# A change to a kernel

A Trainium2 kernel in raw Bass. Each change is traced through the code before it is run; then its result is given, and at the end why.

## The inputs

From the reference program:

~~~python
kernel_name = 'mk_decoder_preln_d2_seqx_r4_6f22cf'
~~~

The reference program's inputs, by name, type and shape:

~~~text
x: float32 [2, 512, 512]
ctx_2048: float32 [2, 1024, 512]
L0_attn_W_in: float32 [2048, 512]
L0_attn_conv_w: float32 [1024, 1024]
L0_attn_W_x: float32 [160, 1024]
L0_attn_W_dt: float32 [1024, 128]
L0_attn_b_dt: float32 [1024]
L0_attn_D: float32 [1024]
L0_attn_W_out: float32 [512, 1024]
L0_xattn_wq: float32 [512, 512]
L0_xattn_bq: float32 [512]
L0_xattn_wkv: float32 [1024, 512]
L0_xattn_bkv: float32 [1024]
L0_xattn_wp: float32 [512, 512]
L0_xattn_bp: float32 [512]
L0_ffn_sw1: float32 [256, 512]
L0_ffn_swg: float32 [256, 512]
L0_ffn_sw2: float32 [512, 256]
L0_ffn_rw1: float32 [16, 256, 128]
L0_ffn_rwg: float32 [16, 256, 128]
L0_ffn_rw2: float32 [16, 128, 256]
L0_ffn_Wg: float32 [16, 512]
L0_ffn_Wdown: float32 [128, 512]
L0_ffn_Wup: float32 [512, 128]
L0_ffn_biases: float32 [16]
L1_attn_qkv_w: float32 [6144, 512]
L1_attn_out_w: float32 [512, 2048]
L1_attn_gate_w: float32 [2048, 512]
L1_attn_norm_w: float32 [2048]
L1_xattn_Wq: float32 [512, 512]
L1_xattn_Wg: float32 [512, 512]
L1_xattn_bg: float32 [512]
L1_xattn_Wkv: float32 [1024, 512]
L1_xattn_Wo: float32 [512, 512]
L1_ffn_gate_w: float32 [2048, 512]
L1_ffn_up_w: float32 [2048, 512]
L1_ffn_down_w: float32 [512, 2048]
~~~

## The kernel

This version passes the check below. Parts that the changes do not touch are left out, as marked.

~~~python
import numpy as np
import concourse.bass as bass
from concourse import mybir
F32 = mybir.dt.float32
BF16 = mybir.dt.bfloat16
U32 = mybir.dt.uint32
F32R = mybir.dt.float32r
ALU = mybir.AluOpType
ACT = mybir.ActivationFunctionType
AX = mybir.AxisListType
P = 128
TOK, DM = 1024, 512
TT, KD = TOK // P, DM // P
BANK = 512
# ... lines 15 to 30 left out
class Core:
# ... lines 32 to 45 left out
        self.ps = nc.alloc_psum_tensor("ps", [P, 8, BANK], F32)
        self.w_rows = nc.dram_tensor("w_rows", (16, TOK), F32, kind="Internal").ap()
        self.f_rows = nc.dram_tensor("f_rows", (len(FJOBS), P, KD, BANK), F32, kind="Internal").ap()
    def at(self, name, shape, dt, kb):
        off = self.base + int(kb * 1024)
        return self.nc.alloc_sbuf_tensor_at(name, shape, dt, offset=off)
# ... lines 52 to 213 left out
def mixer(c):
# ... lines 215 to 249 left out
    with nc.Block() as block:
# ... lines 251 to 293 left out
        def _(dve):
            for i, (_, src, dst) in enumerate(SPLITS):
# ... lines 296 to 326 left out
    with nc.Block() as block:
# ... lines 328 to 346 left out
        def _(pe):
            for j, (n, m) in enumerate(JOBS):
# ... lines 349 to 374 left out
        def _(act):
# ... lines 376 to 381 left out
            for j, (n, m) in enumerate(JOBS):
# ... lines 383 to 399 left out
        def _(dve):
            dve.wait_ge(in_d, 16)
            for j, (n, m) in enumerate(JOBS):
# ... lines 403 to 457 left out
def int8_rows(c, tag, src, ints, scale, n, start=None):
    nc, dve = c.nc, c.nc.vector
    step = c.sem(f"{tag}_step")
    inv = c.at(f"{tag}_inv", [P, n], F32, 50.5)
    nc.vector.tensor_reduce(scale[:], src[:], AX.X, ALU.max, apply_absolute_value=True).then_inc(step, 1)
    dve.wait_ge(step, 1)
    nc.vector.tensor_scalar(scale[:], scale[:], 1.0 / 127.0, 1e-8, ALU.mult, ALU.max).then_inc(step, 1)
    dve.wait_ge(step, 2)
    nc.vector.reciprocal(inv[:], scale[:]).then_inc(step, 1)
    dve.wait_ge(step, 3)
    for j in range(n):
        nc.vector.tensor_scalar(src[:, j, :], src[:, j, :], inv[:, j:j + 1], ROUND, ALU.mult, ALU.add).then_inc(step, 1)
    for j in range(n):
        dve.wait_ge(step, 4 + j)
        last = nc.vector.tensor_scalar(ints[:, j, :], src[:, j, :], -ROUND, None, ALU.add)
    return last
class TokenNorm:
    def __init__(self, c, tag):
        self.c = c
        self.stats_done, self.aggr_done, self.var_done, self.rstd_done, self.normed = (
            c.sem(f"{tag}_{n}") for n in ("stats_done", "aggr_done", "var_done", "rstd_done", "normed"))
        self.measured = self.groups = self.rooted = 0
    def measure_dve(self, dve, t):
        c, nc = self.c, self.c.nc
        self.measured += 1
        nc.vector.bn_stats(c.stats[:, t, :], c.x[:, t, :]).then_inc(self.stats_done, 1)
        dve.wait_ge(self.stats_done, self.measured)
        nc.vector.bn_aggr(c.mv[:, t, :], c.stats[:, t, :]).then_inc(self.aggr_done, 1)
    def variance_dve(self, dve, tiles):
        c = self.c
        dve.wait_ge(self.aggr_done, self.measured)
        c.nc.vector.tensor_scalar(c.var_eps[:, tiles], c.mv[:, tiles, 1], 1e-5, None, ALU.add).then_inc(self.var_done, 1)
    def root_pool(self, pool, tiles):
        c = self.c
        self.rooted += 1
        pool.wait_ge(self.var_done, self.rooted)
        c.nc.gpsimd.tensor_tensor(c.rstd[:, tiles], c.var_eps[:, tiles], c.neg_half[:, tiles], ALU.pow).then_inc(self.rstd_done, 1)
    def scale_dve(self, dve, t, group):
        c = self.c
        dve.wait_ge(self.rstd_done, group)
        c.nc.vector.tensor_scalar(c.xn[:, t, :], c.x[:, t, :], c.mv[:, t, 0:1], c.rstd[:, t:t + 1],
                                  ALU.subtract, ALU.mult).then_inc(self.normed, 1)
class AttentionStart:
    def __init__(self, c):
        self.wkT = c.at("b_wkT", [P, KD, DM], F32, 52)
        self.ctxT = c.at("b_ctxT_first", [P, 2, KD, CHUNK], F32, 60)
        self.wvT = c.at("b_wvT", [P, KD, DM], F32, 68)
        self.wk_parts = [c.at("b_wk_high", [P, KD, DM], F32R, 132), c.at("b_wk_low", [P, KD, DM], F32R, 140)]
        self.wv_parts = [c.at("b_wv_high", [P, KD, DM], F32R, 180), c.at("b_wv_low", [P, KD, DM], F32R, 188)]
        self.ctx_parts = [c.at("b_ctx_high_first", [P, 2, KD, CHUNK], F32R, 16),
                          c.at("b_ctx_low_first", [P, 2, KD, CHUNK], F32R, 24)]
        self.bv = c.at("b_bv", [P, DM], F32, 196)
        self.bq = c.at("b_bq", [P, KD], F32, 50.0625)
        self.bk = c.at("b_bk", [P, KD], F32, 50.125)
        self.sx = c.at("b_sx", [P, TT], F32, 50.1875)
        self.sx_inv = c.at("b_sx_inv", [P, TT], F32, 50.5)
def cross_attention(c):
    nc, start = c.nc, c.start
    H, DH, KEYS = 16, 32, 1024
    KT = KEYS // P
    KF = c.at("b_KF", [P, KD, CTX], F32, 52)
    V = c.at("b_V", [P, CTX // P, H, DH], F32, 84)
    wk_parts, wv_parts, bv, bq, bk, sx = start.wk_parts, start.wv_parts, start.bv, start.bq, start.bk, start.sx
    wq = c.at("b_wq", [P, KD, DM], F32, 100)
    wp = c.at("b_wp", [P, KD, DM], F32, 108)
    wqT = c.at("b_wqT", [P, KD, DM], BF16, 116)
    wq_int = c.at("b_wq_int", [P, KD, DM], BF16, 120)
    wp_int = c.at("b_wp_int", [P, KD, DM], BF16, 124)
    sx_row = c.at("b_sx_row", [P, TOK], F32, 128)
    xq = c.at("b_xq", [P, TT, DM], BF16, 148)
    xqF = c.at("b_xqF", [P, KD, TOK], BF16, 156)
    q_raw = c.at("b_q_raw", [P, 2, BANK], F32, 164)
    ctxT = c.at("b_ctxT", [P, 2, KD, CHUNK], F32, 168)
    ctx_parts = [c.at("b_ctx_high", [P, 2, KD, CHUNK], F32R, 32), c.at("b_ctx_low", [P, 2, KD, CHUNK], F32R, 40)]
    qF = c.at("b_qF", [P, KD, TOK], F32, 16)
    o = c.at("b_o", [P, TT, DM], F32, 32)
    bp = c.at("b_bp", [P, DM], F32, 46)
    kS = [c.at(f"b_kS{i}", [P, 4, KEYS], F32R, kb) for i, kb in enumerate((116, 132))]
    qS = [c.at(f"b_qS{i}", [P, 4, BANK], F32R, kb) for i, kb in enumerate((148, 168))]
    k_parts = c.at("b_k_parts", [P, 2, KEYS], F32R, 156)
# ... lines 538 to 543 stand in the diff
    nm_parts = c.at("b_nm_parts", [16, 2, 2, P], F32R, 204.75)
    nm = c.at("b_nm", [P, 2, 16], F32, 206.75)
    oinv = c.at("b_oinv", [P, 2, 4, 2], F32, 206.875)
    mark = c.at("b_mark", [1, 1], F32, 206.9375)
    last_max = c.at("b_last_max", [P, TT // 2], F32, 207)
    so_inv = c.at("b_so_inv", [P, TT], F32, 207.0625)
    oq = c.at("b_oq", [P, TT, DM], BF16, 84)
    oqF = c.at("b_oqF", [P, KD, TOK], BF16, 92)
    tmp = [c.at("b_tmp", [P, 2, DM], F32, 76), c.at("b_tmp_late", [P, 2, DM], F32, 128)]
    swq = c.at("b_swq", [P, KD], F32, 50.25)
    swp = c.at("b_swp", [P, KD], F32, 50.3125)
    so = c.at("b_so", [P, TT], F32, 50.375)
    NC = CTX // CHUNK
    PER = CHUNK // P
    in_wq, in_wp, in_bp = c.sem("b_in_wq"), c.sem("b_in_wp"), c.sem("b_in_bp")
    in_ctx = [c.sem(f"b_in_ctx{slot}") for slot in range(2)]
    ctx_high, ctx_low = c.sem("b_ctx_high"), c.sem("b_ctx_low")
    k_done, k_moved, v_done, v_moved = (c.sem(f"b_{n}") for n in ("k_done", "k_moved", "v_done", "v_moved"))
    x_max, x_scaled, x_rounded, x_int = (c.sem(f"b_{n}") for n in ("x_max", "x_scaled", "x_rounded", "x_int"))
    wq_ready, wp_ready = c.sem("b_wq_ready"), c.sem("b_wp_ready")
    turned, turned_act, turned_dve = c.sem("b_turned"), c.sem("b_turned_act"), c.sem("b_turned_dve")
    spread, spread_moved = c.sem("b_spread"), c.sem("b_spread_moved")
    scales_ready = c.sem("b_scales_ready")
    q_done, q_scaled, q_ready = c.sem("b_q_done"), c.sem("b_q_scaled"), c.sem("b_q_ready")
    first_norm = TokenNorm(c, "b_ln")
    SOURCES = ([(xq, xqF, t) for t in range(TT)] + [(wq_int, wqT, m) for m in range(KD)]
               + [(wp_int, wpT, m) for m in range(KD)])
    X_TURNS = TT + KD
    def turn_target(j):
        _, dst, m = SOURCES[j]
        return dst[:, :, m * P:(m + 1) * P]
    def turned_bank(j):
        return c.ps[:, j % 4, 0:BANK // 2].bitcast(BF16).rearrange("p (k t) -> p k t", k=KD)
    def context_parts(n):
        return [x[:, n % 2] for x in (start.ctx_parts if n < 2 else ctx_parts)]
    GROUPS = [(b, f) for b in range(2) for f in range(KD)]
    NG, QT = len(GROUPS), BANK // P
    UNITS = 4 * QT
    PAIRS = 2 * NG
# ... lines 583 to 589 stand in the diff
    split_done, split_low, v_ready = c.sem("b_split_done"), c.sem("b_split_low"), c.sem("b_v_ready")
    job_done, job_read = c.sem("b_job_done"), c.sem("b_job_read")
    nm_split, ones_set, vones_set = (c.sem(f"b_{n}") for n in ("nm_split", "ones_set", "vones_set"))
    st_done, exp_done, av_done = (c.sem(f"b_{n}") for n in ("st_done", "exp_done", "av_done"))
    o_moved, inv_done = c.sem("b_o_moved"), c.sem("b_inv_done")
    SLOTS = 2 * TURNS_PER * 2
    LEAD, TURN_AT = 6, 11
    JOBS, JOBS_AT = [("max", 0, u) for u in range(UNITS)] + [("turn", 0, 0)], []
    FIRST_JOBS = len(JOBS)
    def first_slot(g, u):
        return SLOTS * (g - 1) - LEAD + u if g > 1 else 3 + 10 * u // UNITS
    for slot in range(2 * NSS + 5):
        g, here = slot // SLOTS, len(JOBS)
        JOBS += [("max", gg, u) for gg in range(1, NG) for u in range(UNITS) if first_slot(gg, u) == slot]
        q = (slot - 3) // (2 * TURNS_PER) - 1
        if slot == 2 * (TURNS_PER * (q + 1) + 1) + 1 and 0 <= q < PAIRS:
            JOBS.append(("pair", q, 0))
        if g + 1 < NG and slot % SLOTS == (TURN_AT if g else 13):
            JOBS.append(("turn", g + 1, 0))
        if slot == 20:
            JOBS.append(("spread", 0, 0))
        if g == 4 and 11 <= slot % SLOTS < 15:
            JOBS.append(("oturn", slot % SLOTS - 11, 0))
        if slot in range(4 * SLOTS + 14, 4 * SLOTS + 22, 2):
            JOBS.append(("oproj", (slot - 4 * SLOTS - 14) // 2, 0))
        if g == 6 and 5 <= slot % SLOTS < 9:
            JOBS.append(("xturn", slot % SLOTS - 5, 0))
        JOBS_AT.append(range(here, len(JOBS)))
    LAST_PAIR = len(JOBS) - 1
    STEPS_AT = {4 * SLOTS + at: step for at, step in
                [(4 + t, ("maxima", t)) for t in range(4)] + [(8, ("scales", 0))] + [(9 + t, ("rounded", t)) for t in range(4)]
                + [(15 + 2 * t, ("residual", t)) for t in range(4)] + [(23 + t, ("stats", t)) for t in range(4)]
                + [(27, ("variance", 0))] + [(34 + t, ("normed", t)) for t in range(4)]
                + [(60 + t, ("most", 4 + t)) for t in range(4)]
                + [(24 + 2 * t - 4 * SLOTS, ("bias", t)) for t in range(TT)]}
    head = c.head = ExpertsHead(c)
    biased = c.sem("b_biased")
    o_max, o_scaled, o_rounded = c.sem("b_o_max"), c.sem("b_o_scaled"), c.sem("b_o_rounded")
    added, stats_done, aggr_done, var_done, rstd_done, normed = (
        c.sem(f"c_ln_{n}") for n in ("added", "stats_done", "aggr_done", "var_done", "rstd_done", "normed"))
    oturned, oturned_moved, out_done, out_scaled, xturned, x_moved = (
        c.sem(f"b_{n}") for n in ("oturned", "oturned_moved", "out_done", "out_scaled", "xturned", "x_moved"))
    def token_rows(t):
        return slice(t * P, (t + 1) * P)
    def as_bf16(bank):
        return c.ps[:, bank, 0:BANK // 2].bitcast(BF16).rearrange("p (k t) -> p k t", k=KD)
# ... lines 636 to 641 stand in the diff
            sp.dma_start(kS[s_][place * DH:(place + 1) * DH, h, :].bitcast(F32),
                         k_parts[rows, part, :].bitcast(F32)).then_inc(in_st[s_][h], 16)
        for place, part in enumerate((0, 1, 0)):
            sp.dma_start(qS[s_][place * DH:(place + 1) * DH, h, :].bitcast(F32),
                         q_parts[rows, part, :].bitcast(F32)).then_inc(in_st[s_][h], 16)
    def maxima_rows(sp, g):
        s_ = g % 2
        sp.wait_ge(nm_split, 2 * (g + 1))
        for part in range(2):
            for h in range(4):
                sp.dma_start(qS[s_][96 + part:97 + part, h, :].bitcast(F32),
                             nm_parts[h * QT:(h + 1) * QT, s_, part, :].bitcast(F32)).then_inc(in_rows[s_], 16)
    def maximum_pe(pe, j):
        _, g, u = JOBS[j]
        h, t, s_, banks = u // QT, u % QT, g % 2, 2 * (j % 2)
        if t == 0:
            pe.wait_ge(in_st[s_][h], 96 * (g // 2 + 1))
        for n in range(2):
            last = nc.tensor.matmul(c.ps[:, banks + n, :], qS[s_][0:96, h, t * P:(t + 1) * P],
                                    kS[s_][0:96, h, n * BANK:(n + 1) * BANK], start=True, stop=True)
        return last
    def turn_maxima_pe(pe, j):
        _, g, _ = JOBS[j]
        pe.wait_ge(job_read, JOBS.index(("max", g, UNITS - 1)) + 1)
        return nc.tensor.transpose(c.ps[0:16, 2 * (j % 2), 0:P], nm[:, g % 2, :], c.ident[:])
    def maximum_dve(j):
        _, g, u = JOBS[j]
        banks = 2 * (j % 2)
        nc.vector.tensor_reduce(nm[:, g % 2, u:u + 1], c.ps[:, banks:banks + 2, :], AX.XY, ALU.max,
                                negate=True).then_inc(job_read, 1)
    def turn_maxima_dve(dve, j):
        _, g, _ = JOBS[j]
        moved = c.ps[0:16, 2 * (j % 2), 0:P]
        if g >= 2:
            dve.wait_ge(in_rows[g % 2], 128 * (g // 2))
        nc.vector.tensor_copy(nm_parts[:, g % 2, 0, :], moved).then_inc(nm_split, 1)
        dve.wait_ge(nm_split, 2 * g + 1)
        nc.vector.tensor_tensor(nm_parts[:, g % 2, 1, :], moved, nm_parts[:, g % 2, 0, :].bitcast(F32),
                                ALU.subtract).then_inc(nm_split, 1)
        dve.wait_ge(nm_split, 2 * (g + 1))
        nc.vector.memset(mark[:], 0.0).then_inc(job_read, 1)
    def split_group(pool, g, part):
        b, f = GROUPS[g]
        k, q = KF[:, f, b * KEYS:(b + 1) * KEYS], qF[:, f, b * BANK:(b + 1) * BANK]
        if part == 0:
            for h in range(4):
                pool.wait_ge(in_st[(g - 1) % 2][h], 96 * ((g - 1) // 2 + 1))
        src, parts = ((k, k_parts), (q, q_parts))[part % 2]
        if part < 2:
            nc.gpsimd.tensor_copy(parts[:, 0, :], src).then_inc(split_done, 1)
        else:
            pool.wait_ge(split_done, 2 + 4 * (g - 1) + part - 1)
            nc.gpsimd.tensor_tensor(parts[:, 1, :], src, parts[:, 0, :].bitcast(F32), ALU.subtract).then_inc(split_done, 1)
    QJOBS = 2 * KD
    FIRST_AT = {n: list(range(lo, hi)) for n, lo, hi in ((4, 0, 2), (5, 2, 8), (6, 8, 14), (7, 14, 17))}
    with nc.Block() as block:
        @block.sync
        def _(sp):
            ctx = tiled(c.dram["ctxT"])
            def context(n):
                if n >= 4:
                    sp.wait_ge(ctx_low, n - 3)
                sp.dma_start(ctxT[:, n % 2], ctx[:, :, n * CHUNK:(n + 1) * CHUNK]).then_inc(in_ctx[n % 2], 16)
            context(2)
            sp.dma_start(wq[:], tiled(c.dram["b_wq"])).then_inc(in_wq, 16)
            context(3)
            sp.dma_start(wp[:], tiled(c.dram["b_wp"])).then_inc(in_wp, 16)
            context(4)
            context(5)
            context(6)
            sp.wait_ge(split_done, 2)
            sp.wait_ge(split_low, 2)
            sp.wait_ge(q_ready, QJOBS)
            sp.wait_ge(turned, len(SOURCES))
            for h in range(4):
                split_rows(sp, 0, h)
                if h == 1:
                    context(7)
            maxima_rows(sp, 0)
            sp.wait_ge(in_rows[0], 128)
        @block.tensor
        def _(pe):
# ... lines 724 to 788 left out
            for n in range(4, NC):
                units = [(keys, m) for m in range(KD)] + [(values, i) for i in range(PER)]
                jobs = list(FIRST_AT[n])
                for at, (product, i) in enumerate(units):
# ... lines 793 to 796 left out
        def _(act):
# ... lines 798 to 833 left out
            nc.scalar.activation(k_parts[:, 0, :], KF[:, 0, 0:KEYS], ACT.Copy).then_inc(split_done, 1)
            nc.scalar.activation(q_parts[:, 0, :], qF[:, 0, 0:BANK], ACT.Copy).then_inc(split_done, 1)
# ... lines 836 to 845 left out
        def _(dve):
# ... lines 847 to 893 left out
            nc.vector.tensor_scalar(swq[:], swq[:], DH ** -0.5, None, ALU.mult).then_inc(scales_ready, 1)
            nc.vector.tensor_scalar(bq[:], bq[:], DH ** -0.5, None, ALU.mult).then_inc(scales_ready, 1)
            move_turned(0, X_TURNS)
            dve.wait_ge(in_wp, 16)
            int8_rows(c, "b_wp8", wp, wp_int, swp, KD).then_inc(wp_ready, 1)
            move_values(2)
            low_context(4)
            dve.wait_ge(scales_ready, 2)
            dve.wait_ge(spread_moved, 1)
            for j in range(QJOBS):
                n, m = j // KD, j % KD
                dve.wait_ge(q_done, j + 1)
                if j >= 2:
                    dve.wait_ge(q_ready, j - 1)
                nc.vector.scalar_tensor_tensor(q_raw[:, j % 2, :], c.ps[:, j % 4, :], swq[:, m:m + 1],
                                               sx_row[:, n * BANK:(n + 1) * BANK], ALU.mult, ALU.mult).then_inc(q_scaled, 1)
            move_turned(X_TURNS, len(SOURCES))
            dve.wait_ge(split_done, 1)
            nc.vector.tensor_tensor(k_parts[:, 1, :], KF[:, 0, 0:KEYS], k_parts[:, 0, :].bitcast(F32), ALU.subtract).then_inc(split_low, 1)
            dve.wait_ge(split_done, 2)
            nc.vector.tensor_tensor(q_parts[:, 1, :], qF[:, 0, 0:BANK], q_parts[:, 0, :].bitcast(F32), ALU.subtract).then_inc(split_low, 1)
            move_values(3)
            low_context(5)
            nc.vector.memset(VS[:], 1.0).then_inc(vones_set, 1)
            dve.wait_ge(q_ready, QJOBS)
            nc.vector.memset(kS[0][96:98, :, :].bitcast(F32), 1.0).then_inc(ones_set, 1)
            for n in range(4, NC):
                jobs = list(FIRST_AT[n])
                units = [(None, m) for m in range(KD)] + [(move_value, i) for i in range(PER)]
                for at, (move, i) in enumerate(units):
                    if move:
                        move(n, i)
                    if len(units) - at <= len(jobs) or (n == 7 and jobs and at != 2):
                        first_job(jobs.pop(0))
                if n + 2 < NC:
                    low_context(n + 2)
    with nc.Block() as block:
        @block.gpsimd
        def _(pool):
            def values(q):
                b, f = GROUPS[q // 2]
                if q == 0:
                    pool.wait_ge(vones_set, 1)
                if q >= 2:
                    pool.wait_ge(av_done, KT * (q - 1))
                for hh in range(2):
                    nc.gpsimd.tensor_copy(VS[:, 2 * (q % 2) + hh, 0:KT * VW].rearrange("p (k d) -> p k d", k=KT)[:, :, 0:DH],
                                          V[:, b * KT:(b + 1) * KT, 4 * f + 2 * (q % 2) + hh, :]).then_inc(v_ready, 1)
            values(0)
            for g in range(NG):
                values(2 * g + 1)
                if g + 2 < NG:
                    for part in range(4):
                        split_group(pool, g + 2, part)
                if g == 6:
                    pool.wait_ge(var_done, 1)
                    nc.gpsimd.tensor_tensor(c.rstd[:, 0:4], c.var_eps[:, 0:4], c.neg_half[:, 0:4], ALU.pow).then_inc(rstd_done, 1)
                if g + 1 < NG:
                    values(2 * g + 2)
            for t in range(4, TT):
                pool.wait_ge(var_done, t - 2)
                nc.gpsimd.tensor_tensor(c.rstd[:, t:t + 1], c.var_eps[:, t:t + 1], c.neg_half[:, t:t + 1],
                                        ALU.pow).then_inc(rstd_done, 1)
            for i in range(2):
                head.low_down(pool, i)
        @block.sync
        def _(sp):
            def stack(g, h):
                sp.wait_ge(split_done, 2 + 4 * g)
                if g >= 2:
                    sp.wait_ge(st_done, TILES * (g - 2) + 2 * KT * (h // 2 + 1))
                split_rows(sp, g, h)
            sp.dma_start(bp[:], c.dram["b_bp"].partition_broadcast(P)).then_inc(in_bp, 16)
            for g in range(NG):
                for h in range(2):
                    if g + 1 < NG:
                        stack(g + 1, h)
                if g >= 1:
                    maxima_rows(sp, g)
                for h in range(2, 4):
# ... lines 974 to 979 stand in the diff
            head.load_up(sp, 0)
            sp.wait_ge(av_done, KT * PAIRS)
            head.load_up(sp, 1)
            head.store_routes(sp)
            sp.wait_ge(head.r2_low, 2)
        @block.tensor
        def _(pe):
            def turn_output(t, bank):
                pe.wait_ge(o_rounded, 2 * (t + 1))
                for k in range(KD):
                    last = nc.tensor.transpose(as_bf16(bank)[:, k, :], oq[:, t, k * P:(k + 1) * P], c.identb[:])
                return last
            def project_output(t, bank):
                for k in range(KD):
                    last = nc.tensor.matmul(c.ps[:, bank, :], oqF[:, k, token_rows(t)], wpT[:, k, :],
                                            start=k == 0, stop=k == KD - 1)
                return last
            def turn_x(t, bank):
                pe.wait_ge(normed, t + 1)
                for k in range(KD):
                    last = nc.tensor.transpose(c.ps[:, bank, k * P:(k + 1) * P], c.xn[:, t, k * P:(k + 1) * P], c.ident[:])
                return last
            def job(j):
                kind, g, u = JOBS[j]
                banks = 2 * (j % 2)
                if j >= 2:
                    pe.wait_ge(job_read, j - 1)
                if kind == "max":
                    last = maximum_pe(pe, j)
                elif kind == "turn":
                    last = turn_maxima_pe(pe, j)
                elif kind == "spread":
                    for m in range(KD):
                        last = nc.tensor.matmul(c.ps[:, banks, m * P:(m + 1) * P],
                                                swp[:, m:m + 1].to_broadcast([P, P]), c.ident[:], start=True, stop=True)
                elif kind == "oturn":
                    last = turn_output(g, banks)
                elif kind == "oproj":
                    pe.wait_ge(job_read, JOBS.index(("oturn", g, 0)) + 1)
                    last = project_output(g, banks)
                elif kind == "xturn":
                    last = turn_x(g, banks)
                else:
                    pe.wait_ge(o_moved, g + 1)
                    for t in range(QT):
                        last = nc.tensor.transpose(c.ps[:, banks, t * P:(t + 1) * P], oT[:, t * P:(t + 1) * P], c.ident[:])
                last.then_inc(job_done, 1)
            def scores(n):
                q, k, hh = tile_of(n)
                g, h = q // 2, 2 * (q % 2) + hh
                if n % TILES == 0:
                    pe.wait_ge(in_rows[g % 2], 128 * (g // 2 + 1))
                if g == 1 and n % TILES == 0:
                    pe.wait_ge(ones_set, 2)
                if n >= BANKS:
                    pe.wait_ge(exp_done, n - BANKS + 1)
                nc.tensor.matmul(c.ps[:, 4 + n % BANKS, :], kS[g % 2][0:98, h, k * P:(k + 1) * P], qS[g % 2][0:98, h, :],
                                 start=True, stop=True).then_inc(st_done, 1)
            def weigh(n):
                q, k, _ = tile_of(n)
                if k == 0:
                    pe.wait_ge(v_ready, 2 * (q + 1))
                    if q >= 1:
                        pe.wait_ge(o_moved, q)
# ... lines 1044 to 1050 stand in the diff
            for ss in range(NSS + 1):
                for half in range(2):
                    if ss < NSS:
                        scores(4 * ss + 2 * half)
# ... lines 1055 to 1063 stand in the diff
                pe.wait_ge(oturned_moved, t - 3)
                project_output(t, t - 4).then_inc(out_done, 1)
            def late_turn_x(t):
                turn_x(t, t - 4).then_inc(xturned, 1)
            pe.wait_ge(exp_done, NT)
            pe.wait_ge(job_read, JOBS.index(("xturn", 3, 0)) + 1)
            head.logits(pe, 0)
            job(LAST_PAIR)
            head.logits(pe, 1)
            pe.wait_ge(o_moved, PAIRS)
            head.latent(pe, 0)
            late_turn_output(4)
            head.shared(pe, 0, "sg")
            for t in range(5, TT):
                late_turn_output(t)
            late_project_output(4)
            head.shared(pe, 0, "s1")
            for t in range(5, TT):
                late_project_output(t)
            late_turn_x(4)
            head.shared(pe, 1, "sg")
            late_turn_x(5)
            head.shared(pe, 1, "s1")
            late_turn_x(6)
            for t in (2, 3):
                head.logits(pe, t)
            late_turn_x(7)
            pe.wait_ge(x_moved, 2)
            for t in (4, 5):
                head.logits(pe, t)
            pe.wait_ge(x_moved, 4)
            for t in (6, 7):
                head.logits(pe, t)
            head.latent(pe, 1)
            head.shared(pe, 2, "sg")
            head.shared(pe, 2, "s1")
            head.shared(pe, 3, "sg")
            head.turn_routes(pe)
            head.shared(pe, 3, "s1")
        @block.scalar
        def _(act):
            def move_result(q):
                act.wait_ge(av_done, KT * (q + 1))
                if q >= 1:
                    act.wait_ge(job_done, JOBS.index(("pair", q - 1, 0)) + 1)
                nc.scalar.activation(oT[:], c.ps[:, 7, :], ACT.Copy).then_inc(o_moved, 1)
            for n in range(NT):
# ... lines 1111 to 1117 stand in the diff
            def late_move_output(t):
                act.wait_ge(oturned, t - 3)
                nc.scalar.activation(oqF[:, :, token_rows(t)], as_bf16(t - 4), ACT.Copy).then_inc(oturned_moved, 1)
            def late_move_x(t):
                act.wait_ge(xturned, t - 3)
                nc.scalar.activation(c.xF[:, :, token_rows(t)], c.ps[:, t - 4, :].rearrange("p (k t) -> p k t", k=KD),
                                     ACT.Copy).then_inc(x_moved, 1)
            head.high_latent(act, 0)
            late_move_output(4)
            head.square_gate(act, 0)
            for t in range(5, TT):
                late_move_output(t)
            head.high_down(act, 0)
            late_move_x(4)
            head.square_gate(act, 1)
            late_move_x(5)
            late_move_x(6)
            late_move_x(7)
            head.high_down(act, 1)
            act.wait_ge(out_done, 4)
            head.high_weights(act, 0)
            head.probabilities(act)
            head.high_latent(act, 1)
            head.high_weights(act, 1)
            head.square_gate(act, 2)
            head.high_weights(act, 2)
            head.square_gate(act, 3)
            head.move_routes(act)
            head.high_weights(act, 3)
        @block.vector
        def _(dve):
            def four(half):
                return slice(4 * half, 4 * half + 4)
            def scales(half):
                dve.wait_ge(o_max, 4 + 6 * half)
                nc.vector.tensor_scalar(so[:, four(half)], so[:, four(half)], 1.0 / 127.0, 1e-8, ALU.mult,
                                        ALU.max).then_inc(o_scaled, 1)
                dve.wait_ge(o_scaled, 2 * half + 1)
                nc.vector.reciprocal(so_inv[:, four(half)], so[:, four(half)]).then_inc(o_scaled, 1)
            def rounded(t):
                dve.wait_ge(o_scaled, 2 * (t // 4) + 2)
                nc.vector.tensor_scalar(o[:, t, :], o[:, t, :], so_inv[:, t:t + 1], ROUND, ALU.mult,
                                        ALU.add).then_inc(o_rounded, 1)
                dve.wait_ge(o_rounded, 2 * t + 1)
                nc.vector.tensor_scalar(oq[:, t, :], o[:, t, :], -ROUND, None, ALU.add).then_inc(o_rounded, 1)
            def scale_output(t, bank):
                return nc.vector.scalar_tensor_tensor(tmp[t // 4][:, t % 2, :], c.ps[:, bank, :], so[:, t:t + 1], swp_row[:],
                                                      ALU.mult, ALU.mult)
            def residual(t):
                dve.wait_ge(biased, TT)
                nc.vector.tensor_tensor(c.x[:, t, :], c.x[:, t, :], tmp[t // 4][:, t % 2, :], ALU.add).then_inc(added, 1)
            def stats(t):
                dve.wait_ge(added, t + 1)
                nc.vector.bn_stats(c.stats[:, t, :], c.x[:, t, :]).then_inc(stats_done, 1)
                dve.wait_ge(stats_done, t + 1)
                nc.vector.bn_aggr(c.mv[:, t, :], c.stats[:, t, :]).then_inc(aggr_done, 1)
            def variance(tiles):
                dve.wait_ge(aggr_done, tiles.stop)
                nc.vector.tensor_scalar(c.var_eps[:, tiles], c.mv[:, tiles, 1], 1e-5, None, ALU.add).then_inc(var_done, 1)
            def scale_x(t):
                dve.wait_ge(rstd_done, max(1, t - 2))
                nc.vector.tensor_scalar(c.xn[:, t, :], c.x[:, t, :], c.mv[:, t, 0:1], c.rstd[:, t:t + 1],
                                        ALU.subtract, ALU.mult).then_inc(normed, 1)
            def step(kind, t):
                if kind == "maxima":
                    dve.wait_ge(job_read, JOBS.index(("pair", 7, 0)) + 1)
                    nc.vector.tensor_reduce(so[:, t:t + 1], o[:, t, :], AX.X, ALU.max, apply_absolute_value=True).then_inc(o_max, 1)
                elif kind == "scales":
                    scales(0)
                elif kind == "rounded":
                    dve.wait_ge(v_ready, 16)
                    rounded(t)
                elif kind == "residual":
                    dve.wait_ge(job_read, JOBS.index(("oproj", t, 0)) + 1)
                    residual(t)
                elif kind == "stats":
                    stats(t)
                elif kind == "variance":
                    variance(four(0))
                elif kind == "normed":
# ... lines 1198 to 1233 left out
            for slot, here in enumerate(JOBS_AT):
                for j in here:
                    job(j)
                if slot in STEPS_AT:
                    step(*STEPS_AT[slot])
# ... lines 1239 to 1262 left out
class ExpertsHead:
    E, LAT, HID, SCALE = 16, 128, 256, 2.5
    KH = HID // P
    def __init__(self, c):
# ... lines 1267 to 1284 left out
        self.prob = c.at("c_prob", [P, TT, E], F32, 156)
# ... lines 1286 to 1292 left out
        self.w_row = [c.at(f"c_w_row{i}", [P, TOK], F32, kb) for i, kb in enumerate((52, 56))]
# ... lines 1294 to 1389 left out
    def probabilities(self, act):
        c = self.c
        act.wait_ge(self.logit_done, TT)
        c.nc.scalar.activation(self.prob[:].rearrange("p t e -> p (t e)"), c.ps[:, 6, 0:TT * self.E],
# ... lines 1394 to 1411 left out
    def route(self, dve):
        nc, E, step = self.c.nc, self.E, self.step
        prob, sel, rest, top, total, w = self.prob, self.sel, self.rest, self.top, self.total, self.w
# ... lines 1415 to 1420 left out
        chained(nc.vector.tensor_tensor(sel[:], prob[:], self.bias[:].unsqueeze(1).to_broadcast([P, TT, E]), ALU.add))
# ... lines 1422 to 1429 left out
        chained(nc.vector.tensor_tensor(sel[:], sel[:], prob[:], ALU.mult))
# ... lines 1431 to 1438 left out
def experts(c):
# ... lines 1440 to 1447 left out
    h = [c.at(f"c_h{i}", [P, BANK], F32, kb) for i, kb in enumerate((128, 130, 176, 178))]
# ... lines 1449 to 1457 left out
    with nc.Block() as block:
# ... lines 1459 to 1510 left out
        def _(pool):
            for j, (e, n, m) in enumerate(UP):
# ... lines 1513 to 1517 left out
        def _(dve):
# ... lines 1519 to 1523 left out
            for j, (e, n, m) in enumerate(UP):
# ... lines 1525 to 1542 left out
def linear_attention(c):
# ... lines 1544 to 1548 left out
    at = 52.0
    def take(name, shape, dt, kb):
        nonlocal at
        at += kb
        return c.at(f"d_{name}", shape, dt, at - kb)
# ... lines 1554 to 1572 left out
    S = take("S", [P, CH - 1, 2, P], F32, 3)
# ... lines 1574 to 1615 left out
    def pair_weights(sp, p):
        for i, name in enumerate(("d_wq", "d_wk", "d_wg")):
# ... lines 1618 to 1646 left out
    with nc.Block() as block:
# ... lines 1648 to 1697 left out
        def _(pe):
# ... lines 1699 to 1744 left out
            def products(p, b):
# ... lines 1746 to 1750 left out
                for ch in range(CH):
                    tok = slice((b * CH + ch) * P, (b * CH + ch + 1) * P)
                    for hh in range(2):
                        rows = slice(hh * D, (hh + 1) * D)
                        last = nc.tensor.matmul(c.ps[:, 2 + (j + hh) % 2, ch * P:(ch + 1) * P], kF[rows, tok], qF[rows, tok],
# ... lines 1756 to 1776 left out
            def outputs(p):
# ... lines 1778 to 1780 left out
                for b in range(2):
                    if p >= 1:
                        pe.wait_ge(ga_done, 2 * (p - 1) + b + 1)
                    for ch in range(CH):
                        t = b * CH + ch
                        col = slice(ch * P, (ch + 1) * P)
                        if ch > 0:
                            for hh in range(2):
                                nc.tensor.matmul(c.ps[hh * D:(hh + 1) * D, 6 + b, col], S[:, ch - 1, b, hh * D:(hh + 1) * D],
                                                 qD[:, t * P:(t + 1) * P], start=True, stop=False, skip_group_check=True)
                        for hh in range(2):
                            h = p % GP * 2 + hh
                            last = nc.tensor.matmul(c.ps[hh * D:(hh + 1) * D, 6 + b, col], v[:, t, h * D:(h + 1) * D],
                                                    A[:, b, hh, ch, :], start=ch == 0, stop=True, skip_group_check=True)
# ... lines 1795 to 1845 left out
        def _(act):
# ... lines 1847 to 1931 left out
            for i, (loaded, count, raw, parts) in enumerate(c_splits):
                act.wait_ge(loaded, count)
                if i == 2:
                    for slot in range(FSLOTS):
                        act.wait_ge(stored_f[slot], 16 * (FUNITS // FSLOTS))
# ... lines 1937 to 1961 left out
        def _(dve):
# ... lines 1963 to 1993 left out
            def mask_products(p, b):
                dve.wait_ge(in_g[p % 3], 32 * (p // 3 + 1))
                for hh in range(2):
                    j = a_jobs(p) + 2 * b + hh
# ... lines 1998 to 2000 left out
                    nc.vector.tensor_tensor(A[:, b, hh, :, :], c.ps[:, 2 + j % 2, :].rearrange("p (c i) -> p c i", i=P),
                                            mask[:, p % 3, hh, :].unsqueeze(1).to_broadcast([P, CH, P]),
# ... lines 2003 to 2012 left out
            def states(p):
# ... lines 2014 to 2016 left out
                for ch in range(CH - 1):
                    for hh in range(2):
                        rows, cols = slice(hh * D, (hh + 1) * D), slice(hh * D, (hh + 1) * D)
                        new = c.ps[rows, 4:6, ch * P + hh * D:ch * P + (hh + 1) * D]
# ... lines 2021 to 2025 left out
                        if hh == 0:
# ... lines 2027 to 2143 left out
def gated_cross_attention(c):
# ... lines 2145 to 2153 left out
    in_ctx = [c.sem(f"e_in_ctx{slot}") for slot in range(2)]
# ... lines 2155 to 2160 left out
    with nc.Block() as block:
# ... lines 2162 to 2197 left out
        def _(act):
# ... lines 2199 to 2202 left out
            for j in range(ST):
# ... lines 2204 to 2208 left out
                nc.scalar.activation(ex[:, j % 2, :], ex[:, j % 2, :], ACT.Exp, scale=-1.0).then_inc(k_exp, 1)
# ... lines 2210 to 2281 left out
def mx_feed_forward(c):
# ... lines 2283 to 2286 left out
    def parts(name, shape, kb, size):
        return [c.at(f"f_{name}_high", shape, F32R, kb), c.at(f"f_{name}_low", shape, F32R, kb + size)]
# ... lines 2289 to 2291 left out
    raw = [c.at(f"f_{name}_turned", [P, 2, KD, BANK], F32, kb) for name, kb in (("gT", 68), ("uT", 100), ("dT", 132))]
# ... lines 2293 to 2329 left out
    TURN_AT = {e: i for i, e in enumerate(TURNS)}
# ... lines 2331 to 2379 left out
    with nc.Block() as block:
# ... lines 2381 to 2417 left out
        def _(dve):
# ... lines 2419 to 2479 left out
            for j, (n, m) in enumerate(JOBS):
# ... lines 2481 to 2488 left out
            for j, (b, m) in enumerate(JOBS):
# ... lines 2490 to 2543 left out
        def _(pe):
# ... lines 2545 to 2588 left out
            for j, (n, m) in enumerate(JOBS):
# ... lines 2590 to 2601 left out
            for j, (n, m) in enumerate(JOBS):
# ... lines 2603 to 2650 left out
        def _(act):
# ... lines 2652 to 2667 left out
            for j in range(NJ):
# ... lines 2669 to 2673 left out
                nc.scalar.activation(e.ex[:, j % 2, :], e.ex[:, j % 2, :], ACT.Exp, scale=-1.0).then_inc(q_exp, 1)
            for j, (n, m) in enumerate(JOBS):
# ... lines 2676 to 2763 left out
~~~

## The check

Each version is built for the chip and then run in the instruction-level simulator with its race detector on. The run must end, and the outputs must be finite and agree with the reference within bounds. A version can fail by a data race, a semaphore race, a deadlock, NaN or inf, wrong values, a read of memory that it has not written, or a refusal by the build. The simulator fills memory that was never written with NaN and refuses most reads of bytes that still belong to an earlier tile.

## Change 1, to the kernel above

~~~diff
--- before.py
+++ after.py
@@ -538,6 +538,8 @@
     q_parts = c.at("b_q_parts", [P, 2, BANK], F32R, 164)
     wpT = c.at("b_wpT", [P, KD, DM], BF16, 176)
     pr = c.at("b_pr", [P, 8, BANK], F32, 180)
+    pr_early = [c.at(f"b_pr_early{i}", [P, 2, BANK], F32, kb) for i, kb in enumerate((52, 60))]
+    pr_late = c.at("b_pr_late", [P, 4, BANK], F32, 68)
     swp_row = c.at("b_swp_row", [P, DM], F32, 196)
     oT = c.at("b_oT", [P, BANK], F32, 198)
     VS = c.at("b_VS", [P, 4, KT * (DH + 1) + DH], F32, 200)
@@ -583,7 +585,8 @@
     TILES, NT = 4 * KT, 4 * KT * NG
     TURNS_PER = 2 * KT // 4
     NSS = PAIRS * TURNS_PER
-    RING, BANKS = 8, 3
+    RING, BANKS = 12, 3
+    PR_LATE = 11 * 4 * KT // 2
     VW, VPAD = DH + 1, 2 * DH
     in_st = [[c.sem(f"b_in_st{i}{h}") for h in range(4)] for i in range(2)]
     in_rows = [c.sem(f"b_in_rows{i}") for i in range(2)]
@@ -636,6 +639,11 @@
     def tile_of(n):
         ss, i = n // 4, n % 4
         return ss // TURNS_PER, 2 * (ss % TURNS_PER) + i // 2, i % 2
+    def prob(n):
+        slot = n % RING
+        if slot < 8:
+            return pr[:, slot, :]
+        return pr_early[slot % 8 // 2][:, slot % 2, :] if n < PR_LATE else pr_late[:, slot - 8, :]
     def split_rows(sp, g, h):
         s_, rows = g % 2, slice(h * DH, (h + 1) * DH)
         for place, part in enumerate((0, 0, 1)):
@@ -974,6 +982,7 @@
                     if g + 1 < NG:
                         stack(g + 1, h)
                 if g == 5:
+                    sp.wait_ge(av_done, PR_LATE // 2)
                     head.load_shared(sp)
             sp.wait_ge(st_done, NT)
             head.load_down(sp)
@@ -1044,7 +1053,7 @@
                 pe.wait_ge(exp_done, n + 2)
                 for hh in range(2):
                     last = nc.tensor.matmul(c.ps[2 * DH * hh:2 * DH * (hh + 1), 7, :],
-                                            VS[:, 2 * (q % 2) + hh, k * VW:k * VW + VPAD], pr[:, (n + hh) % RING, :],
+                                            VS[:, 2 * (q % 2) + hh, k * VW:k * VW + VPAD], prob(n + hh),
                                             start=k == 0, stop=k == KT - 1)
                 last.then_inc(av_done, 1)
             pe.wait_ge(ones_set, 1)
@@ -1055,9 +1064,9 @@
                         scores(4 * ss + 2 * half + 1)
                     for j in JOBS_AT[2 * ss + half]:
                         job(j)
-                if ss >= 1:
-                    weigh(4 * (ss - 1))
-                    weigh(4 * (ss - 1) + 2)
+                if ss >= 2 and ss % 2 == 0:
+                    for n in range(4 * (ss - 2), 4 * ss, 2):
+                        weigh(n)
             def late_turn_output(t):
                 turn_output(t, t - 4).then_inc(oturned, 1)
             def late_project_output(t):
@@ -1111,7 +1120,9 @@
                 act.wait_ge(st_done, n + 1)
                 if n >= RING:
                     act.wait_ge(av_done, (n - RING) // 2 + 1)
-                nc.scalar.activation(pr[:, n % RING, :], c.ps[:, 4 + n % BANKS, :], ACT.Exp).then_inc(exp_done, 1)
+                if n == PR_LATE:
+                    act.wait_ge(split_done, 2 + 4 * 6)
+                nc.scalar.activation(prob(n), c.ps[:, 4 + n % BANKS, :], ACT.Exp).then_inc(exp_done, 1)
                 if n >= 2 * KT and n % (2 * KT) == 3:
                     move_result(n // (2 * KT) - 1)
             move_result(PAIRS - 1)
~~~

### Trace

1. The hunks in order:
- Two `pr_early` tensors of [P,2,512] F32 (4 KiB each) at 52 and 60, and `pr_late` of [P,4,512] F32 (8 KiB) at 68.
- `RING` goes from 8 to 12; `PR_LATE = 11*4*8//2 = 176`.
- `prob(n)` maps n to a slice.
- SP waits for `av_done` 88 before `head.load_shared`.
- `weigh` reads `prob(n + hh)`.
- PE weighs eight tiles on every even `ss` instead of four on each `ss`.
- ACT waits for `split_done` 26 at n = 176 and writes `prob(n)`.

2. Constants. KT=8, NG=8, TILES=32, NT=256, PAIRS=16, TURNS_PER=4, NSS=64, SLOTS=16. `KF` is [P,4,CTX] with two KEYS halves, so CTX=2048 and each row f is 8 KiB. Row f=0 is 52-60, f=1 is 60-68, f=2 is 68-76, f=3 is 76-84; half b=0 is the first 4 KiB of each.

3. `prob`. Slots 8 and 9 give `pr_early[0][:,0]` and `[:,1]`; slots 10 and 11 give `pr_early[1][:,0]` and `[:,1]`. Late slots 8..11 give `pr_late` 0..3. All are distinct [128,512] F32 slices, the same shape and dtype as `pr`. A weighed pair (n, n+1) starts even and 176 is even, so no pair straddles the switch. The first use of each slot is an ACT write; PE then waits `exp_done >= n + 2`. No unwritten bytes are read.

4. Does `pr_early` overwrite live keys? 52-56 is KF of group 0 (b=0,f=0) and 60-64 is group 1 (b=0,f=1). Group 0 is read in the earlier Block by ACT and DVE, and SP there waits `split_done` 2 and `split_low` 2. Group 1: the second Block's pool splits only `g + 2`, from 2 upward, while `stack(1, h)` needs `split_done` 6. Its four splits must therefore belong to the earlier Block (lines 836-845 are left out). Groups 4 and 5 live at 56-60 and 64-68, which `pr_early` avoids. The suspicion closes on those addresses and the Block boundary.

5. Does `pr_late` overwrite live keys? 68-72 is group 2 and 72-76 is group 6. `split_done` holds 2 from group 0 and 4 per group after, so 2+4*6=26 means all four splits of group 6 are complete. ACT waits for it immediately before n=176, the first late write (176%12=8). Later writes follow on the same queue. Group 7 is at 80-84. This closes.

6. Ring reuse. `exp(n)` waits `av_done >= (n-12)//2+1`. n=12 needs 1, meaning tiles 0 and 1 were read; n=13 needs 1 as well. n=19 needs 4, tiles 0..7. Each write waits for the reader of n-12. For late slots the first use has no earlier tile there. Correct.

7. Can the coarser weighing deadlock the ring? Before weighing at even `ss`, tiles below 4(ss-2) are weighed, so `av_done` is 2ss-4. The largest exp that can be requested is 4ss+3, needing (4ss-9)//2+1 = 2ss-4. This fits exactly. First trips: ss=2 scores 8..11 with no ring wait, then weighs 0..6; ss=3 scores 12..15, where exp 15 needs 2 and has 4; ss=4 scores 16..19, where exp 19 needs 4 and has 4, then weighs 8..14. Last: ss=64 has no scores; exp 255 needs 122, and at ss=62 weighing raised `av_done` to 124. ss=64 weighs 248..254, giving 128. All 128 pairs are covered once.

8. `move_result` on ACT. After exp 16(q+1)+3 it waits `av_done` 8(q+1). For q=0 that is after exp 19 and needs 8; PE reaches 8 at the end of ss=4 and its wait there is only `exp_done` 16. Score 19 waits `exp_done` 17, before the move. The same congruence holds for every q since 4(q+1) is even. The pair job stands at slot 8q+11, ss=4q+5, after the weighing at 4q+4. `weigh(16q)` now runs at ss=4q+2 and waits `o_moved` q, produced after exp 16q+3, whose score is in ss=4q. Bank 7 stays guarded by that wait. `move_result(q)` also needs the pair q-1 job, at ss=4q+1, which is earlier.

9. Pool. `values(q)` waits `av_done` 8(q-1), reached at ss=4q-4; `v_ready` is needed at ss=4q+2. Group 3 splitting follows `values(3)` at `av_done` 16, reached at ss=8; its first maximum is at slot 26, ss=13. Group 6 splitting follows `values(9)`, `av_done` 64, ss=32, and needs stack 5, whose strongest wait is `st_done` 128. None of these needs exp 176, so the new ACT wait does not form a cycle.

10. SP wait for 88 at g=5. It follows all of stack(6,h) and `maxima_rows(5)`. PE reaches 88 at the end of ss=44, weighing 168..174, which needs `exp_done` 176, i.e. exps through n=175 and not the gated exp. Jobs up to slot 89 end with maximum (6,15), served by stack 6. The first job needing later SP work is maximum (7,0) at slot 90, in ss=45, after 88 is reached. stack(7,0) needs `st_done` 176, already met, and `split_done` 30, where `values(11)` needs `av_done` 80. Group 6 rows are needed at n=192. No cycle.

11. Is 88 enough for `load_shared`? The last early tile in use is n=167; 88 covers every tile through 175. The increment sits on the second matmul of a pair, and the Trainium skill, in "TensorE: Matmul & The Clock Gate", says matmuls complete in program order. Whatever `load_shared` writes in 52-68 is ordered.

12. Could `load_shared`, `load_down` or `load_up(0)` write 68-76 before `av_done` 128? Their destinations are in lines left out. `load_down` follows only `st_done` 256, so it would race if it used these bytes. `load_up(1)` has the 128 wait. No printed line places a destination of these loads there; `w_row` is at 52 and 56, `tmp` at 76. This remains open without evidence of fault.

13. Operands: ACT writes SBUF from PSUM, PE reads F32 SBUF as before; accumulation over k=0..7 keeps its order and start/stop flags. PSUM banks 4-6 and 7 are unchanged.

14. Every visible dependency closes, with the ring fitting exactly. The riskiest new access is ACT's write of `pr_late` over group 6's keys, closed by `act.wait_ge(split_done, 2 + 4 * 6)`. The remaining doubt is a race with a hidden head load into 68-76. The forecast is a pass.

Verdict before the run: it passes the check (chance of passing: 80 in 100).

### Result

The version passed the check. It also gave the right result on a Trainium2 chip.

## Why change 1 passed

A near version failed with a data race:

~~~text
RaceCondition: Single-core race (core 0)
WRITE(b_pr_late_1525) without proper synchronization with prior op WRITE(xn_51) which is DVE instruction #429, but this WRITE is only synchronized with DVE instructions through #428.
[cut]
~~~

From that version to this one:

~~~diff
--- before.py
+++ after.py
@@ -540,5 +540,5 @@
     pr = c.at("b_pr", [P, 8, BANK], F32, 180)
     pr_early = [c.at(f"b_pr_early{i}", [P, 2, BANK], F32, kb) for i, kb in enumerate((52, 60))]
-    pr_late = c.at("b_pr_late", [P, 4, BANK], F32, 32)
+    pr_late = c.at("b_pr_late", [P, 4, BANK], F32, 68)
     swp_row = c.at("b_swp_row", [P, DM], F32, 196)
     oT = c.at("b_oT", [P, BANK], F32, 198)
@@ -1122,5 +1122,5 @@
                     act.wait_ge(av_done, (n - RING) // 2 + 1)
                 if n == PR_LATE:
-                    act.wait_ge(o_rounded, 8)
+                    act.wait_ge(split_done, 2 + 4 * 6)
                 nc.scalar.activation(prob(n), c.ps[:, 4 + n % BANKS, :], ACT.Exp).then_inc(exp_done, 1)
                 if n >= 2 * KT and n % (2 * KT) == 3:
~~~

The riskiest new accesses are ACT's writes of `pr_late`, 8 KiB at 68, i.e. 68 to 76. `KF` starts at 52 with 8 KiB per f, so these bytes hold the keys of groups 2 and 6. Their readers are parts 0 and 2 of the pool's four `split_group` operations per group; each of the four adds 1 to `split_done`. Group 6 is complete at 2 + 4 * 6 = 26, and `act.wait_ge(split_done, 2 + 4 * 6)` stands directly before the first late write, n = 176. Reuse is held by `av_done`.

The near version put `pr_late` at 32, over 32 to 40, and waited `o_rounded` 8. That covers the four `rounded` steps that read `o`, at slots 73 to 76. The message names `xn_51`, DVE #429, against a write synchronized only through #428. `xn` is written by `scale_x` in the `normed` steps at slots 98 to 101, while late tiles run from slot 88 to the end. `o_rounded` 8 cannot order those writes. The race reported between the two writes shows that `xn` shares bytes with 32 to 40; its exact placement is left out, and the message does not name the tile.

The deciding rule comes from code and message: borrowed bytes must be free of every other user for the whole span, not only of the last reader before it. Moving to 68 leaves `xn` alone. The chip run was right as well.

The trace in hindsight. The forecast was right. Step 5 decided it: group 2 at 68 to 72, group 6 at 72 to 76, and 26 as the count that ends the group 6 splits. Step 7's exact fit recounts: exp 4ss+3 needs 2ss-4 and an even `ss` starts with 2ss-4.

Step 10 has one false point: it says that reaching 88 does not need the gated exp. Before PE weighs at ss=44 it issues scores 176 to 179, and score 179 waits `exp_done` 177, which is exp 176. There is still no cycle, because `split_done` 26 depends on nothing behind SP's wait for 88.

Step 4 rested on left-out lines for group 1's splits, and steps 11 and 12 on the unseen destinations of the head loads. The pass settles, for the simulator's detector, that no head load races with `pr_early` or `pr_late`.

To carry over. When a ring is extended into borrowed SBUF, list every tensor that uses those bytes until the last ring tile, later writers included, and check that the new wait counts the last user of the earlier data.
